# A change to a kernel

A Trainium2 kernel in raw Bass. Each change is traced through the code before it is run; then its result is given, and at the end why.

## The inputs

The reference program's inputs, by name, type and shape:

~~~text
x: float32 [512, 512]
src: int32 [8192]
dst: int32 [8192]
edge_attr_8: float32 [8192, 8]
L0_gnn_Wq: float32 [512, 512]
L0_gnn_bq: float32 [512]
L0_gnn_Wk: float32 [512, 512]
L0_gnn_bk: float32 [512]
L0_gnn_Wv: float32 [512, 512]
L0_gnn_bv: float32 [512]
L0_gnn_Wo: float32 [512, 512]
L0_gnn_bo: float32 [512]
L0_gnn_ln1_g: float32 [512]
L0_gnn_ln1_b: float32 [512]
L0_gnn_ln2_g: float32 [512]
L0_gnn_ln2_b: float32 [512]
L0_gnn_W1: float32 [512, 1024]
L0_gnn_b1: float32 [1024]
L0_gnn_W2: float32 [1024, 512]
L0_gnn_b2: float32 [512]
L1_gnn_W_l: float32 [512, 512]
L1_gnn_b_l: float32 [512]
L1_gnn_W_r: float32 [512, 512]
L1_gnn_gamma: float32 [512]
L1_gnn_beta: float32 [512]
L2_gnn_W1: float32 [512, 1024]
L2_gnn_b1: float32 [1024]
L2_gnn_W2: float32 [1024, 512]
L2_gnn_b2: float32 [512]
L3_gnn_eps: float32 []
L3_gnn_W1: float32 [512, 512]
L3_gnn_b1: float32 [512]
L3_gnn_W2: float32 [512, 512]
L3_gnn_b2: float32 [512]
L3_gnn_gamma: float32 [512]
L3_gnn_beta: float32 [512]
~~~

## The kernel

This version passes the check below. Parts that the changes do not touch are left out, as marked.

~~~python
from collections import namedtuple
from contextlib import ExitStack
import concourse.bass as bass
from concourse import mybir
ALU = mybir.AluOpType
ACT = mybir.ActivationFunctionType
AX = mybir.AxisListType
F32 = mybir.dt.float32
F32R = mybir.dt.float32r
BF16 = mybir.dt.bfloat16
F16 = mybir.dt.float16
I32 = mybir.dt.int32
U16 = mybir.dt.uint16
P = 128
N = 512
D = 512
# ... lines 17 to 21 left out
NT = N // P
# ... lines 23 to 31 left out
assert NT * TAKEN + NT * LEFT == N and LEFT * NT <= BW and NBK == NT * BLOCKS + 1
SLOTS = 100
GROUP = 4
NG = SLOTS // GROUP
RING = 2
ACC = 4
STAGES = 3
FIXED = SLOTS - GROUP
MAX_TRIPS = -(-(ET * NBK - FIXED) // GROUP)
# ... lines 41 to 49 left out
COLS = {}
for _name, _tiles in (("bq", NT), ("bk", NT), ("ln1_g", NT), ("ln1_b", NT), ("ln2_g", NT), ("ln2_b", NT),
                      ("b1_0", FT), ("b_l", NT), ("gamma1", NT), ("beta1", NT), ("b1_2", FT), ("b1_3", NT)):
    COLS[_name] = (sum(t for _, t in COLS.values()), _tiles)
N_COLS = sum(t for _, t in COLS.values())
ROWS = ("bv", "bo", "b2_0", "b2_2", "b2_3", "gamma3", "beta3")
Place = namedtuple("Place", ("full", "rounded"))
def gnn_kernel(nc, x, src, dst, bias, eps, cols, rows, wq, wk, wv, wo, w1_0, w2_0,
               wl_t, wr_t, w1_2, w2_2, w1_3t, w2_3t, out):
    ctx = ExitStack()
    with ctx:
        def sb(name, shape, dt=F32):
            return ctx.enter_context(nc.sbuf_tensor(name, shape, dt))
        def sb_rounded(name, shape):
            at = nc.sbuf_base
            assert at % 32 == 0
# ... lines 66 to 68 left out
        def k_major(w):
            return w.rearrange("(k p) n -> p k n", p=P)
# ... lines 71 to 74 left out
        t_sb, t_sb_r = sb_rounded("t_sb", [P, NT, N])
# ... lines 76 to 81 left out
        wslot, wslot_r = sb_rounded("wslot", [P, 4, NT, D])
# ... lines 83 to 87 left out
        ident_b = sb("ident_b", [P, P], BF16)
        before = sb("before", [P, P])
        loop_i = sb("loop_i", [P, P])
        ones = sb("ones", [P, P])
        picked = sb("picked", [P, 2, SLOTS])
        slot1 = sb("slot1", [P, SLOTS])
# ... lines 94 to 100 left out
        rows_u = sb("rows_u", [1, SLOTS], U16)
# ... lines 102 to 123 left out
        steps = rcnt_sb[:, 0:1 + SLOTS]
# ... lines 125 to 128 left out
        for name, words in (("mask", SLOTS * BW), ("bias", HP * P), ("src", P), ("dst", P), ("low", P),
                            ("hot", SLOTS), ("pick", 2 * SLOTS), ("order", 2 * ET)):
# ... lines 131 to 133 left out
        att_b = cuts["bias"].rearrange("p (h e) -> p h e", h=HP)
# ... lines 135 to 149 left out
        wp = wslot_r[:, 3, :, :].rearrange("p t n -> p (t n)")[:, 0:SLOTS * 2 * KW].rearrange(
            "p (s a k) -> p s a k", a=2, k=KW)
        st_ring = c1_r[:, :, :].rearrange("p t n -> p (t n)")[:, 0:RING * GROUP * 2 * BROWS].rearrange(
            "p (g a w k) -> p g a w k", g=RING, w=BW, k=KW)
        hot_ring = wide_r[:, 0:RING * GROUP, :].rearrange("p (g s) n -> p g s n", g=RING)
        c2 = wslot[:, 0, :, :]
        by_head = big[:, :, :].rearrange("p (t k) n -> p t k n", k=KW)
        counts = by_head[:, :, H, :]
        warm = ident_b[:, :].unsqueeze(1).broadcast_to([P, N // P, P])
        no_edge = t_sb
        q_hi, q_lo, k_lo = x_sb_r, q_t_r, k_t_r
        k_hi = wslot_r[:, 0, :, :]
# ... lines 162 to 168 left out
        t_at = both(lambda a: a[:, :, :], t_sb, t_sb_r)
# ... lines 170 to 173 left out
        t_lo = both(lambda a: a[:, 3, :, :], wslot, wslot_r)
        wide_at = both(lambda a: a[:, :, :], wide, wide_r)
        wide_lo = both(lambda a: a[:, 1:3, :, :].rearrange("p s t n -> p (s t) n"), wslot, wslot_r)
        c1_hi, c1_lo = both(lambda a: a[:, :, :], q_t, q_t_r), both(lambda a: a[:, :, :], k_t, k_t_r)
        c2_hi = t_lo
        c2_lo = both(lambda a: a[:, 0, :, :], wslot, wslot_r)
# ... lines 180 to 183 left out
        def colp(name, t):
            a, _ = COLS[name]
            return col[:, a + t:a + t + 1]
# ... lines 187 to 189 left out
        bank = [acc[:, i * N:(i + 1) * N] for i in range(ACC)]
        bank += [ctx.enter_context(nc.psum_tensor(f"bank{i}", [P, N], F32)) for i in range(ACC, 8)]
        S = {name: sem(name) for name in (
            "x_in0", "x_in1", "x_in2", "x_in3", "src_in", "dst_in", "bias_in", "cols_in", "rows_in", "eps_in",
            "wq_in", "wk_in", "wv_in",
            "wo_in", "w1_0_in", "w1_0_hi", "w1_0_lo", "w2_0_in", "w2_0_hi", "w2_0_lo", "w_lr_in", "w_lr_hi",
            "w_lr_lo", "w1_2_in", "w1_2_hi", "w1_2_lo", "w2_2_in", "w2_2_hi", "w2_2_lo", "w_3_in", "w_3_hi",
            "w_3_lo", "hi_scalar", "lo_vector", "wo_hi", "wo_lo", "base_ready",
            "rcnt_ready", "dinv_ready", "c1_parts_ready", "loops_added", "c2_hi_ready", "mean_ready",
            "out_done", "vector_order", "scalar_order", "pool_order", "consts", "tables",
            "eps_column", "ln_var", "ln_std", "ln_coef", "h_ready", "z_ready",
            "bias_top", "bias_turned", "bias_column", "bias_spread", "bias_low", "lows_mm", "lows_ready", "weights_exp", "turned", "t_ready",
# ... lines 202 to 209 stand in the diff
            "agg2_mm", "agg2_ready", "gcn1_mm", "gcn1_ready", "gcn2_mm", "gcn2_ready", "agg2b_mm", "agg3_mm",
            "agg3_ready", "gin1_mm", "gin1_ready", "gin2_mm", "b2_rows", "out_ready")}
        parts, made = {}, {"hi_scalar": 0, "lo_vector": 0}
        for name, tiles in (("att", NT), ("ff_in", NT), ("ff_mid", FT), ("h1", NT), ("h1_t", NT), ("mean", NT), ("y", NT),
                            ("gcn_in", NT), ("gcn_mid", FT), ("gcn_out", NT), ("h3", NT), ("gin_in", NT),
                            ("gin_mid", NT)):
            hi_by, lo_by = "scalar", "vector"
            hi_by, lo_by = "hi_" + hi_by, "lo_" + lo_by
# ... lines 218 to 227 stand in the diff
            if b == NBK - 1:
                return [((t, slice(TAKEN, P)), t * LEFT, LEFT) for t in range(NT)]
            first = b % BLOCKS
            return [((b // BLOCKS, slice(first, first + (BW - 1) * BLOCKS + 1, BLOCKS)), 0, BW)]
        def blocks_out(k, b):
            return 16 * sum(len(block_parts(i)) for i in range(k, b, STAGES))
        block = ctx.enter_context(nc.Block())
        @block.sync
        def _(sp):
# ... lines 237 to 245 stand in the diff
                    sp.dma_start(by_head[nodes, t, :, :],
                                 stage[first * KW:(first + n) * KW, b % STAGES, :]
                                 ).then_inc(S[f"b_out{b % STAGES}"], 16)
            for k in range(STAGES):
                sp.wait_ge(S[f"b_out{k}"], blocks_out(k, NBK))
            sp.sem_inc(S["b_ready"], 1)
            sp.wait_ge(S["weights_read"], 2)
            sp.dma_start(wslot[:, 3, :, :], k_major(wo)).then_inc(S["wo_in"], 16)
            for n in range(1, len(ROWS)):
                sp.dma_start(row_bc[:, n, :], rows[n:n + 1, :].partition_broadcast(P)
                             ).then_inc(S["rows_in"], 16)
            sp.wait_ge(S["st_mm"], UNITS)
            sp.dma_start(c2, counts).then_inc(S["c2_in"], 16)
            for t in range(NT):
                sp.dma_start(x_sb[:, t, :], x[t * P:(t + 1) * P, :]).then_inc(S["x_again"], 16)
            sp.wait_ge(S["c2_in"], 16)
            sp.wait_ge(S["pv_mm"], 2 * NT)
            def load(name, matrix, half=None):
# ... lines 264 to 268 left out
                sp.dma_start(to, k_major(matrix)).then_inc(S[name + "_in"], 16)
            load("w1_0", w1_0)
            load("w2_0", w2_0)
            sp.wait_ge(S["ff1_mm"], FT)
            load("w_lr", wl_t, 0)
            load("w_lr", wr_t, 1)
            sp.wait_ge(S["ff2_mm"], NT)
            load("w1_2", w1_2)
            sp.wait_ge(S["lin1_mm"], NT)
            load("w2_2", w2_2)
            sp.wait_ge(S["gcn1_mm"], FT)
            load("w_3", w1_3t, 0)
            load("w_3", w2_3t, 1)
            for t in range(NT):
                sp.wait_ge(S["out_ready"], t + 1)
                sp.dma_start(out[t * P:(t + 1) * P, :], z_sb[:, t, :]).then_inc(S["out_done"], 16)
            sp.wait_ge(S["out_done"], 16 * NT)
        @block.gpsimd
        def _(pool):
            nc.gpsimd.iota(steps[:, :], [[1, 1 + SLOTS]], base=0, channel_multiplier=0,
# ... lines 289 to 312 left out
        def _(act):
            act.dma_start(idx_dst, dst.rearrange("(t p) -> t p", p=P)).then_inc(S["dst_in"], 16)
            act.dma_start(att_b, bias).then_inc(S["bias_in"], 16)
# ... lines 316 to 319 left out
            def ln_std(n, t):
                act.wait_ge(S["ln_var"], n * NT + t + 1)
                nc.scalar.activation(std[:, t:t + 1], mv[:, t, 1:2], ACT.Sqrt, bias=eps_c[:, 0:1]
                                     ).then_inc(S["ln_std"], 1)
            def twice(name, t, whole, hi, source, function, done, between=None, **kw):
                nc.scalar.activation(hi.rounded[:, t, :], source, function, **kw).then_inc(S[parts[name][0]], 1)
# ... lines 326 to 328 left out
            def ln_relu_parts(n, name, whole, hi, done, ahead=False):
                for t in range(NT):
# ... lines 331 to 333 left out
                    twice(name, t, whole, hi, x_sb[:, t, :], ACT.Relu, done,
                          between=(lambda: ln_std(n, t + 1)) if ahead and t < NT - 1 else None,
                          bias=shift[:, t:t + 1], scale=rstd[:, t:t + 1])
            def ln_relu(n, to, done):
                for t in range(NT):
                    ln_std(n, t)
                    act.wait_ge(S["ln_coef"], n * NT + t + 1)
                    nc.scalar.activation(to[:, t, :], x_sb[:, t, :], ACT.Relu, bias=shift[:, t:t + 1],
                                         scale=rstd[:, t:t + 1]).then_inc(S[done], 1)
            def weight_hi(name, q):
                part = slice(q * FT // 4, (q + 1) * FT // 4)
                lo, hi = weights[name]
                nc.scalar.copy(hi.rounded[:, part, :], lo.full[:, part, :]).then_inc(S[name + "_hi"], 1)
            def to_t(done, banks, to=t_sb, gain=None, offset=None):
                for t in range(NT):
                    act.wait_ge(S["turned"], done + t + 1)
                    kw = {}
                    if gain:
                        kw = dict(bias=colp(offset, t), scale=colp(gain, t))
                    nc.scalar.activation(to[:, t, :], bank[banks + t][:, :], ACT.Identity, **kw
# ... lines 354 to 356 left out
            def ln_stds(n):
                act.wait_ge(S["ln_var"], n * NT + NT)
                nc.scalar.activation(std[:, :], mv[:, :, 1], ACT.Sqrt, bias=eps_c[:, 0:1]).then_inc(S["ln_std"], NT)
            nc.scalar.activation(std[:, 0:1], eps_c[:, :], ACT.Exp).then_inc(S["scalar_order"], 1)
            for t in range(2):
                act.wait_ge(S[f"x_in{t}"], 16)
                nc.scalar.activation(h_sb[:, t, :], x_sb[:, t, :], ACT.Identity, accum_out=x_sums[:, t:t + 1]
# ... lines 364 to 367 left out
            for t in range(2):
                nc.scalar.activation(h_sb[:, t, :], x_sb[:, t, :], ACT.Square, bias=x_means[:, t:t + 1],
# ... lines 370 to 374 left out
            for h in range(HP):
                nc.scalar.activation(att_b[:, h, :], att_b[:, h, :], ACT.Exp, bias=bmax_all[:, h:h + 1]
# ... lines 377 to 382 left out
            for t in range(NT):
                nc.scalar.activation(h_sb[:, t, :], x_sb[:, t, :], ACT.Relu, bias=shift[:, t:t + 1],
                                     scale=rstd[:, t:t + 1]).then_inc(S["h_ready"], 1)
            act.wait_ge(S["weights_mm"], 1)
            for q in range(2):
                from_pe = bank[6 + q][:, 0:4 * SLOTS].rearrange("p (h s) -> p s h", h=4)
                nc.scalar.copy(wp[:, 0:SLOTS, 0, 4 * q:4 * q + 4], from_pe).then_inc(S["w_hi"], 1)
            ln_stds(1)
            act.wait_ge(S["ln_coef"], 2 * NT)
            for t in (2, 3):
                nc.scalar.activation(z_sb[:, t, :], h_sb[:, t, :], ACT.Identity, bias=shift[:, t:t + 1],
                                     scale=rstd[:, t:t + 1]).then_inc(S["z_scalar"], 1)
            act.wait_ge(S["cols_in"], 16)
            def z_turned(t):
                act.wait_ge(S["turned"], t + 1)
                nc.scalar.activation(t_sb[:, t, :], bank[Z_BANKS[t]][:, :], ACT.Identity, bias=colp("ln1_b", t),
                                     scale=colp("ln1_g", t)).then_inc(S["t_ready"], 1)
# ... lines 400 to 410 left out
            for b in range(NBK):
                if b % 8 == 0:
                    _, pairs_end = nc.values_load_multi_w_load_instructions(
# ... lines 414 to 420 left out
                if b >= NBK - ACC:
                    act.sem_inc(S["evacuated"], 1)
                else:
                    nc.scalar.copy(a, zero_c[0:BROWS, :].broadcast_to([BROWS, N])).then_inc(S["evacuated"], 1)
            nc.scalar.activation(std[:, 0:1], zero_c[:, :], ACT.Exp).then_inc(S["scalar_order"], 1)
# ... lines 426 to 431 stand in the diff
            for n in range(UNITS):
                if n == 1:
                    counts_out(2)
                    counts_out(3)
                for a in range(2):
                    i, h = 2 * n + a, 2 * (n % 4) + a
                    e = held_e[:, i % HELD, :]
# ... lines 439 to 444 stand in the diff
            for t in range(NT):
                nc.scalar.copy(c1_hi.rounded[:, t, :], t_lo.full[:, t, :]).then_inc(S["wo_hi"], 1)
            for t in range(NT):
                act.wait_ge(S["turned"], NT + t + 1)
                hi_part("att", t, t_at, bank[t][:, :])
            act.wait_ge(S["deg_parts"], NT)
            nc.scalar.activation(dinv_c[:, :], deg[:, :], ACT.Sqrt, bias=1.0).then_inc(S["deg_std"], 1)
# ... lines 452 to 458 left out
            for t in range(NT):
                act.wait_ge(S["turned"], 2 * NT + t + 1)
                hi_part("ff_in", t, t_at, bank[t][:, :], ACT.Identity, bias=colp("ln2_b", t), scale=colp("ln2_g", t))
            to_t(2 * NT, 0, t_lo.full, "ln2_g", "ln2_b")
            for f in range(FT):
                act.wait_ge(S["ff1_mm"], f + 1)
                twice("ff_mid", f, wide_lo, wide_at, bank[FF1_BANKS[f]][:, :], ACT.Silu, "ff1_ready",
                      bias=colp("b1_0", f))
# ... lines 467 to 480 left out
            for t in range(NT):
                act.wait_ge(S["bn_var"], t + 1)
                nc.scalar.activation(std[:, t:t + 1], mv[:, t, 1:2], ACT.Sqrt, bias=eps_c[:, 0:1]
                                     ).then_inc(S["bn_std"], 1)
                act.wait_ge(S["bn_coef"], t + 1)
                nc.scalar.activation(bn_t[:, t, :], bank[4 + t][:, :], ACT.Relu, bias=shift[:, t:t + 1],
                                     scale=rstd[:, t:t + 1]).then_inc(S["bn_ready"], 1)
            def y_hi(t):
                act.wait_ge(S["ln_coef"], 4 * NT + t + 1)
                hi_part("y", t, spare_at, x_sb[:, t, :], ACT.Relu, bias=shift[:, t:t + 1], scale=rstd[:, t:t + 1])
            def y_whole(t):
                nc.scalar.activation(z_at.full[:, t, :], x_sb[:, t, :], ACT.Relu, bias=shift[:, t:t + 1],
# ... lines 493 to 508 left out
            for f in range(FT):
                act.wait_ge(S["gcn1_mm"], f + 1)
                twice("gcn_mid", f, wide_lo, wide_at, bank[f][:, :], ACT.Relu, "gcn1_ready", bias=colp("b1_2", f))
# ... lines 512 to 518 left out
            for t in range(NT):
                act.wait_ge(S["gin1_mm"], t + 1)
                twice("gin_mid", t, wide_lo, wide_at, bank[4 + t][:, :], ACT.Relu, "gin1_ready", bias=colp("b1_3", t))
# ... lines 522 to 524 left out
        def _(dve):
# ... lines 526 to 530 left out
            def mark(ins):
                order[0] += 1
                ins.then_inc(S["vector_order"], 1)
            def settle():
                dve.wait_ge(S["vector_order"], order[0])
            def split_lo(name, t, whole, hi, lo=None, ready=None):
                hi_by, before_hi, lo_by, _ = parts[name]
# ... lines 538 to 541 left out
                nc.vector.tensor_tensor(to.rounded[:, t, :], whole.full[:, t, :], hi.rounded[:, t, :].bitcast(F32),
                                        ALU.subtract).then_inc(S[lo_by], 1)
            def rest_of(name, t, source, hi, lo, scale=None):
                hi_by, before_hi, lo_by, _ = parts[name]
                dve.wait_ge(S[hi_by], before_hi + t + 1)
                if scale is None:
                    ins = nc.vector.tensor_tensor(lo.rounded[:, t, :], source, hi.rounded[:, t, :].bitcast(F32),
                                                  ALU.subtract)
                else:
                    ins = nc.vector.scalar_tensor_tensor(out=lo.rounded[:, t, :], in0=source, scalar=scale,
                                                         in1=hi.rounded[:, t, :].bitcast(F32), op0=ALU.mult,
                                                         op1=ALU.subtract)
                ins.then_inc(S[lo_by], 1)
            def weight_hi(name, q):
                part = slice(q * FT // 4, (q + 1) * FT // 4)
                lo, hi = weights[name]
                nc.vector.tensor_copy(hi.rounded[:, part, :], lo.full[:, part, :]).then_inc(S[name + "_hi"], 1)
            def weight_lo(name, q, after):
                part = slice(q * FT // 4, (q + 1) * FT // 4)
                lo, hi = weights[name]
                dve.wait_ge(S[name + "_hi"], after)
                nc.vector.tensor_tensor(lo.rounded[:, part, :], lo.full[:, part, :], hi.rounded[:, part, :].bitcast(F32),
# ... lines 564 to 567 left out
            def ln_coef(n, t, divided=False):
                c = slice(t, t + 1)
# ... lines 570 to 575 left out
            def ln_plain(n, t, source):
                dve.wait_ge(S["ln_coef"], n * NT + t + 1)
                nc.vector.tensor_scalar(z_sb[:, t, :], source[:, t, :], rstd[:, t:t + 1], shift[:, t:t + 1],
                                        ALU.mult, ALU.add).then_inc(S["z_ready"], 1)
            nc.vector.memset(eps_c[:, :], LN_EPS).then_inc(S["eps_column"], 1)
            mark(nc.vector.memset(v_sb[:, :, :, DH:DH + 1], 1.0))
            mark(nc.vector.memset(zero_c[:, :], 0.0))
            mark(nc.vector.memset(zero_b[:, :], 0.0))
            mark(nc.vector.memset(ends_u[:, :], 0.0))
            dve.wait_ge(S["tables"], 3)
            mark(nc.vector.tensor_copy(slot1[:, :], steps[:, 1:1 + SLOTS]))
            mark(nc.vector.tensor_single_scalar(high_f, low_f[:, 0:NBK], float(BW - 1), ALU.add))
            dve.wait_ge(S["dst_in"], 16)
            link(nc.vector.tensor_copy(dst_f, idx_dst))
            mark(nc.vector.tensor_reduce(tops[:, 0:1], dst_f, AX.X, ALU.max))
# ... lines 591 to 595 left out
            nc.vector.tensor_tensor(upto, before[0:ET, 0:ET], ident[0:ET, 0:ET], ALU.add
                                    ).then_inc(S["meets_ready"], 1)
            mark(nc.vector.tensor_copy(ident_b[:, :], ident[:, :]))
            dve.wait_ge(S["lows_mm"], 1)
            nc.vector.tensor_scalar(low_b, bank[5][0:NBK, 0:P], -1.0, 1.0, ALU.mult, ALU.add).then_inc(S["lows_ready"], 1)
# ... lines 601 to 613 left out
            mark(nc.vector.tensor_copy(src_f, idx_src))
            dve.wait_ge(S["ends_mm"], 1)
            mark(nc.vector.tensor_copy(ends[:, :], bank[4][0:NBK, ENDS:ENDS + 2]))
            mark(nc.vector.tensor_copy(ends_row[:, 0:NBK], bank[4][0:1, ENDS + 2:ENDS + 2 + NBK]))
# ... lines 618 to 621 left out
            settle()
            mark(nc.vector.scalar_tensor_tensor(out=order_f.rearrange("p (a t) -> p a t", a=2),
# ... lines 624 to 626 left out
                                                op0=ALU.add, op1=ALU.mult))
# ... lines 628 to 636 left out
            def slot_picks(r, base, c):
                def column(first):
                    return slice(first + c.start, first + c.stop)
                dve.wait_ge(S["slots_mm"], r + 1)
                for a in range(2):
                    half = slice(a * ET, (a + 1) * ET)
# ... lines 643 to 645 left out
                nc.vector.tensor_single_scalar(rows_u[:, c], bank[4][0:1, column(NEEDS)], float(NBK + 1),
                                               ALU.add).then_inc(S["rows_ready"], 1)
            def slot_masks(c):
                n = c.stop - c.start
                return nc.vector.tensor_tensor(
                    mask[:, c, :, :], steps[:, 1:1 + BW].unsqueeze(1).unsqueeze(1).broadcast_to([P, n, 2, BW]),
                    picked[:, 1, c].unsqueeze(2).unsqueeze(3).broadcast_to([P, n, 2, BW]), ALU.is_equal)
            def slot_weights(count, c):
                dve.wait_ge(S["w_hi"], 2)
                for q in range(2):
                    from_pe = bank[6 + q][:, 0:4 * SLOTS].rearrange("p (h s) -> p s h", h=4)[:, c, :]
# ... lines 657 to 664 left out
            whole, early = slice(0, SLOTS), slice(0, RING * GROUP)
            later, chunk = slice(RING * GROUP, SLOTS), slice(FIXED, SLOTS)
            next_masks, last_masks = slice(RING * GROUP, 6 * GROUP), slice(6 * GROUP, SLOTS)
            def slot_columns(r, base, c):
                dve.wait_ge(S["picks_mm"], r + 1)
                step(base + 2, nc.vector.tensor_copy(
                    picked[:, :, c], bank[5][:, 0:2 * SLOTS].rearrange("p (a s) -> p a s", a=2)[:, :, c]))
# ... lines 672 to 677 left out
            def left_sides(u, s0):
                c = slice(s0, s0 + GROUP)
# ... lines 680 to 682 left out
                        [P, 2 * GROUP, BW, KW]),
                    wp[:, c, :, :].bitcast(F32).rearrange("p s a k -> p (s a) k").unsqueeze(2).broadcast_to(
                        [P, 2 * GROUP, BW, KW]), ALU.mult).then_inc(S["built"], 1)
            def build(g, u, s0, freed=None):
                one_hots(u, s0, freed=freed)
                left_sides(u, s0)
# ... lines 689 to 699 stand in the diff
                else:
                    ins = nc.vector.tensor_tensor(v_sb[:, t, :, 0:DH],
                                                  bank[4 + t][:, :].rearrange("p (h d) -> p h d", h=H),
                                                  rowp("bv").rearrange("p (h d) -> p h d", h=H), ALU.add)
                ins.then_inc(S["qkv_ready"], 1)
            settle()
# ... lines 706 to 708 left out
            nc.vector.tensor_scalar(bmax_all[:, 0:HP], bank[6][:, P:P + HP], -1.0, W_SHIFT, ALU.mult, ALU.add
# ... lines 710 to 731 left out
            link(nc.vector.tensor_scalar(rounds_f[:, :], ends_row[:, NBK - 1:NBK], float(GROUP - 1 - FIXED),
                                         float(GROUP), ALU.add, ALU.max))
            link(nc.vector.tensor_copy(pairs_i[:, :], rounds_f[:, :]))
            mark(nc.vector.tensor_single_scalar(rounds_i[:, :], pairs_i[:, :], GROUP.bit_length() - 1,
                                                ALU.logical_shift_right))
            nc.vector.tensor_single_scalar(ends_u[:, 0:NBK], ends_row[:, 0:NBK], 1.0, ALU.add
                                           ).then_inc(S["ends_ready"], 1)
            dve.wait_ge(S["cols_in"], 16)
            dve.wait_ge(S["bv_in"], 16)
            settle()
            dve.wait_ge(S["ends_ready"], 1)
            trips = dve.value_load(rounds_i[0:1, 0:1], min_val=1, max_val=MAX_TRIPS)
            for g in range(RING, NG - 1):
# ... lines 745 to 751 stand in the diff
            with nc.vector.Fori(0, trips) as j:
                build(NG - 1, 0, FIXED, j * GROUP + (FIXED - RING * GROUP))
                at = j * 6 + 9
                dve.wait_ge(S["built"], j + NG)
                step(at + 1, nc.vector.tensor_single_scalar(slot1[:, chunk], slot1[:, chunk], float(GROUP), ALU.add))
                slot_table(j + 1, at + 1, chunk)
                slot_picks(j + 1, at + 1, chunk)
                slot_columns(j + 1, at + 1, chunk)
                step(at + 4, slot_masks(chunk), False)
# ... lines 761 to 767 stand in the diff
                nc.vector.tensor_scalar(no_edge[:, m, :], source, 0.0, NO_EDGE, ALU.is_equal, ALU.mult
                                        ).then_inc(S["no_edge_ready"], 1)
            def lowest(n):
                m = n // 4
                dve.wait_ge(S["st_mm"], n + 1)
                dve.wait_ge(S["no_edge_ready"], m + 1)
                for a in range(2):
                    i, h = 2 * n + a, 2 * (n % 4) + a
                    if i >= HELD:
                        dve.wait_ge(S["e_turned"], i - HELD + 1)
                    nc.vector.tensor_tensor_reduce(
                        out=held_e[:, i % HELD, :], in0=bank[2 * (n % 2) + a][:, :], in1=no_edge[:, m, :],
                        scale=-DH ** -0.5, scalar=HIGHEST, op0=ALU.add, op1=ALU.min,
                        accum_out=low_col[:, m, h:h + 1]).then_inc(S["lows_found"], 1)
            def weigh(n):
                m = n // 4
                for a in range(2):
                    h = 2 * (n % 4) + a
                    dve.wait_ge(S["e_turned"], 2 * n + a + 1)
# ... lines 787 to 801 left out
                                        ident[:, :].unsqueeze(1).broadcast_to([P, NT, P]),
                                        column[:, :].unsqueeze(2).broadcast_to([P, NT, P]), ALU.mult
                                        ).then_inc(S["deg_diag"], 1)
            def wo_lo(t):
                dve.wait_ge(S["wo_hi"], t + 1)
                nc.vector.tensor_tensor(t_lo.rounded[:, t, :], t_lo.full[:, t, :],
# ... lines 808 to 818 stand in the diff
                    normalise(n // 2 - 1)
                if n in (5, 7, 9, 11):
                    t = n // 2 - 2
                    nc.vector.tensor_reduce(deg[:, t:t + 1], counts[:, t, :], AX.X, ALU.add
                                            ).then_inc(S["deg_parts"], 1)
                if n == 13:
# ... lines 825 to 830 left out
                if n in (6, 8, 10, 12):
                    mark(nc.vector.tensor_tensor(h_sb[:, n // 2 - 3, :], h_sb[:, n // 2 - 3, :], rowp("bo"), ALU.add))
            settle()
# ... lines 834 to 842 left out
            for t in range(NT + 1):
                if t < NT:
                    dve.wait_ge(S["wo_mm"], t + 1)
                    link(nc.vector.tensor_tensor(h_sb[:, t, :], bank[4 + t][:, :], h_sb[:, t, :], ALU.add))
# ... lines 847 to 858 left out
            for f in range(FT):
                dve.wait_ge(S["ff1_ready"], f + 1)
                split_lo("ff_mid", f, wide_lo, wide_at)
                if f < 2:
                    for t in (2 * f, 2 * f + 1):
                        link(nc.vector.tensor_tensor(h_sb[:, t, :], h_sb[:, t, :], rowp("b2_0"), ALU.add))
                        if t == 0:
                            dve.wait_ge(S["x_again"], 16 * NT)
                        mark(nc.vector.tensor_tensor(h_sb[:, t, :], h_sb[:, t, :], x_sb[:, t, :], ALU.add))
                elif f < 6:
                    weight_lo("w2_0", f - 2, f - 1)
            settle()
# ... lines 871 to 875 left out
            for t in range(NT):
                dve.wait_ge(S["ff2_mm"], t + 1)
                link(nc.vector.tensor_tensor(x_sb[:, t, :], bank[4 + t][:, :], h_sb[:, t, :], ALU.add))
# ... lines 879 to 896 left out
            for t in range(NT):
                d = slice(t * P, (t + 1) * P)
                mark(nc.vector.tensor_tensor(c1[:, t, d], c1[:, t, d], ident[:, :], ALU.add))
            settle()
            for t in range(NT):
                d = slice(t * P, (t + 1) * P)
                mark(nc.vector.tensor_copy(c1_hi.rounded[:, t, d], c1[:, t, d]))
            settle()
            for t in range(NT):
                d = slice(t * P, (t + 1) * P)
                nc.vector.tensor_tensor(c1_lo.rounded[:, t, d], c1[:, t, d], c1_hi.rounded[:, t, d].bitcast(F32),
                                        ALU.subtract).then_inc(S["loops_added"], 1)
            for t in range(NT):
                mark(nc.vector.tensor_tensor(x_sb[:, t, :], x_sb[:, t, :], h_sb[:, t, :], ALU.add))
            settle()
            def bn_coefs(t):
                c = slice(t, t + 1)
# ... lines 914 to 917 left out
                link(nc.vector.scalar_tensor_tensor(out=bn_mean[:, c], in0=mv[:, t, 0:1], scalar=colp("b_l", t),
                                                    in1=colp("b_l", t), op0=ALU.add, op1=ALU.subtract))
# ... lines 920 to 922 left out
                link(nc.vector.tensor_tensor(rstd[:, c], rstd[:, c], colp("gamma1", t), ALU.mult))
                nc.vector.scalar_tensor_tensor(out=shift[:, c], in0=rstd[:, c], scalar=bn_mean[:, c],
                                               in1=colp("beta1", t), op0=ALU.mult, op1=ALU.add
                                               ).then_inc(S["bn_coef"], 1)
            def add_column(c):
                dve.wait_ge(S["back_mm"], c + 1)
                d = slice(c * P, (c + 1) * P)
                return nc.vector.tensor_tensor(x_sb[:, :, d], bank[c][:, :].rearrange("p (t n) -> p t n", t=NT),
                                               x_sb[:, :, d], ALU.add)
            def half_stats(t, half):
                return nc.vector.bn_stats(stats2[:, t, half, :], x_sb[:, t, half * (D // 2):(half + 1) * (D // 2)])
            def add_last(t):
                dve.wait_ge(S["back_mm"], NT + t)
                d = slice(D - P, D)
                return nc.vector.tensor_tensor(x_sb[:, t, d], bank[LAST_BANKS[t]][:, 0:P], x_sb[:, t, d], ALU.add)
# ... lines 938 to 946 left out
            mark(add_column(0))
            bn_coefs(2)
            link(add_column(1))
            for t in (0, 1):
                mark(half_stats(t, 0))
            bn_coefs(3)
            add_column(2).then_inc(S["third_added"], 1)
            for t in (2, 3):
                mark(half_stats(t, 0))
            dve.wait_ge(S["third_added"], 1)
            link(add_last(0))
            for t in range(NT):
                ln_moments(t)
                if t < NT - 1:
                    mark(add_last(t + 1))
                ln_coef(4, t, divided=True)
                if t < NT - 1:
                    settle()
# ... lines 965 to 981 left out
            link(nc.vector.tensor_single_scalar(gin_c[:, :], gin_c[:, :], 1.0, ALU.add))
            link(nc.vector.tensor_scalar(loop_i[:, :], ident[:, :], gin_c[:, 0:1], None, ALU.mult))
            dve.wait_ge(S["c2_in"], 16)
            for t in range(NT):
                d = slice(t * P, (t + 1) * P)
                mark(nc.vector.tensor_tensor(c2[:, t, d], c2[:, t, d], loop_i[:, :], ALU.add))
            settle()
# ... lines 989 to 1000 left out
            for t in range(NT + 1):
                if t < NT:
                    dve.wait_ge(S["agg2b_mm"], t + 1)
                    link(nc.vector.scalar_tensor_tensor(out=h_sb[:, t, :], in0=bank[4 + t][:, :],
                                                        scalar=dinv_c[:, t:t + 1], in1=rowp("b2_2"), op0=ALU.mult,
                                                        op1=ALU.add))
                    link(nc.vector.scalar_tensor_tensor(out=x_sb[:, t, :], in0=h_sb[:, t, :], scalar=0.0,
                                                        in1=x_sb[:, t, :], op0=ALU.max, op1=ALU.add))
# ... lines 1009 to 1013 left out
            for t in range(NT):
                mark(nc.vector.tensor_tensor(x_sb[:, t, :], x_sb[:, t, :], rowp("beta3"), ALU.add))
            settle()
# ... lines 1017 to 1025 left out
            for t in range(NT):
                c = slice(t, t + 1)
# ... lines 1028 to 1031 left out
                mark(nc.vector.scalar_tensor_tensor(out=z_sb[:, t, :], in0=bank[t][:, :], scalar=mv[:, t, 0:1],
# ... lines 1033 to 1035 left out
                nc.vector.scalar_tensor_tensor(out=z_sb[:, t, :], in0=z_sb[:, t, :], scalar=rstd[:, c],
                                               in1=x_sb[:, t, :], op0=ALU.mult, op1=ALU.add
                                               ).then_inc(S["out_ready"], 1)
        @block.tensor
        def _(pe):
            def tile(ap, t):
                return ap[:, t * P:(t + 1) * P]
# ... lines 1043 to 1056 left out
            def halves(hi, lo, n=NT):
                return [(hi.rounded[:, k, :], lo.rounded[:, k, :]) for k in range(n)]
# ... lines 1059 to 1061 left out
            def product_by_row(banks, lhs, rhs, ready, done):
                terms = list(zip(lhs, rhs))
                for n, (a, r) in enumerate(terms):
                    pe.wait_ge(*ready[n][0])
                    for i in range(2):
                        for m, b in enumerate(banks):
                            nc.tensor.matmul(bank[b][:, :], tile(a[0], m), r[i], start=(n == 0 and i == 0), stop=False)
                for m, b in enumerate(banks):
                    for n, (a, r) in enumerate(terms):
# ... lines 1071 to 1075 left out
            def product_in_parts(banks, lhs, rhs, ready, done, group=1, weight_lo=None, second=None, started=False,
                                 by_tile=0, free={}):
                terms = list(zip(lhs, rhs))
                def highs(m):
                    if second and m == NT:
                        pe.wait_ge(*second)
                    for k, (a, r) in enumerate(terms):
# ... lines 1083 to 1086 left out
                for k, (a, r) in enumerate(terms if by_tile else ()):
# ... lines 1088 to 1094 left out
                for m, b in enumerate(banks):
# ... lines 1096 to 1099 left out
                    for k, (a, r) in enumerate(terms):
# ... lines 1101 to 1106 left out
            def keep_warm(b, n):
                for _ in range(n):
                    nc.tensor.matmul(bank[b][:, :].rearrange("p (a n) -> p a n", a=N // P), ident_b[:, :], warm, start=True, stop=True)
            def weight(name, n=FT):
                pe.wait_ge(S[name + "_hi"], 4)
                lo, hi = weights[name]
                if n == NT:
                    lo, hi = (Place(*(v.rearrange("p (k a) n -> p k (a n)", a=2) for v in a)) for a in (lo, hi))
                return halves(hi, lo, n)
            def product(banks, lhs, rhs, done, ready=None, base=0):
                for m, b in enumerate(banks):
                    for k, (a, r) in enumerate(zip(lhs, rhs)):
# ... lines 1119 to 1125 left out
            lo, hi = (0, 1, 2, 3), (4, 5, 6, 7)
# ... lines 1127 to 1141 left out
                pe.wait_ge(S["bias_top"], 1)
                nc.tensor.transpose(bank[6][0:HP, 0:P], bmax[:, 0:HP], ident[:, :]).then_inc(S["bias_turned"], 1)
            def bias_spread():
                pe.wait_ge(S["bias_column"], 1)
                for a in range(2):
                    last = nc.tensor.matmul(bank[6][a * ET:(a + 1) * ET, P:P + HP],
# ... lines 1148 to 1154 stand in the diff
                pe.sem_inc(S["pair_steps"], 1)
                nc.tensor.matmul(bank[4][:, column(PICK)], order_f,
# ... lines 1157 to 1162 stand in the diff
                nc.tensor.matmul(bank[5][:, column(SLOTS)], low_b, slot_hot[:, c], start=False, stop=True
                                 ).then_inc(S["picks_mm"], 1)
                pe.wait_ge(S["weights_exp"], HP)
                if type(r) is not int:
                    pe.wait_ge(S["rows_ready"], r + 1)
                for h in range(HP):
                    if type(r) is int:
                        to = bank[6 + h // 2][:, h % 2 * 2 * SLOTS:(h % 2 + 1) * 2 * SLOTS].rearrange(
# ... lines 1171 to 1188 stand in the diff
                    ins.then_inc(S["qkv_mm"], 1)
            def choices(s0, n=GROUP):
                _, held = nc.values_load_multi_w_load_instructions(
                    rows_u[0:1, s0:s0 + n], engines=[mybir.EngineType.PE], min_val=1, max_val=NBK + 1,
                    skip_runtime_bounds_check_because="a block's number plus one, made on the chip from a table")
                return held
# ... lines 1195 to 1203 left out
            def zeros(banks):
                for b in banks:
                    last = nc.tensor.matmul(bank[b].rearrange("p (a n) -> p a n", n=P),
                                            zero_b[:, 0:1].broadcast_to([P, P]), warm, start=True, stop=True)
# ... lines 1208 to 1212 left out
            pair_table(0, slice(0, SLOTS))
# ... lines 1214 to 1218 left out
            for i, t in enumerate((0, 2, 1, 3)):
# ... lines 1220 to 1224 left out
            for g in range(NG - 1):
                pairs(g, g % RING, held[GROUP * (g % 2):GROUP * (g % 2 + 1)])
# ... lines 1227 to 1229 left out
                    pe.wait_ge(S["weights_read"], 1)
                for n, after in enumerate(qkv_group):
                    if after == g:
                        qkv_step(n)
                if g % 2 == 1 and g < NG - 2:
                    held = choices((g + 1) * GROUP, 2 * GROUP)
# ... lines 1236 to 1247 stand in the diff
                    pe.wait_ge(S["lows_found"], 2 * n - 2)
                for i, (left, right) in enumerate(((q_hi, k_hi), (q_hi, k_lo), (q_lo, k_hi))):
                    for a in range(2):
                        r = slice(a * DH, (a + 1) * DH)
                        last = nc.tensor.matmul(bank[2 * (n % 2) + a][:, :], left[r, k, m * P:(m + 1) * P],
                                                right[r, k, :], start=(i == 0), stop=(i == 2))
                last.then_inc(S["st_mm"], 1)
            def e_turn(n):
                for a in range(2):
                    i = 2 * n + a
                    pe.wait_ge(S["e_ready"], i + 1)
                    if i == 0:
                        pe.wait_ge(S["c1_ready"], 2)
                    if i >= 2:
                        pe.wait_ge(S["p_ready"], i - 1)
                    for t in range(NT):
                        last = nc.tensor.transpose(tile(bank[4 + a], t), tile(held_e[:, i % HELD, :], t), ident[:, :])
                    last.then_inc(S["e_turned"], 1)
            def weighted(n):
                m, half = n // 4, n % 4 // 2
                pe.wait_ge(S["p_ready"], 2 * n + 2)
                if n == 0:
                    pe.wait_ge(S["c1_ready"], NT)
                if n >= 4 and n % 2 == 0:
                    pe.wait_ge(S["att_ready"], n // 2 - 1)
                for a in range(2):
                    h = 2 * (n % 4) + a
                    o = bank[6 + half][:, (h % 4) * (DH + 1):(h % 4 + 1) * (DH + 1)]
                    for t in range(NT):
                        last = nc.tensor.matmul(o, by_head[:, t, h, m * P:(m + 1) * P], v_sb[:, t, h, :],
                                                start=(t == 0), stop=(t == NT - 1))
                if n % 2 == 1:
                    last.then_inc(S["pv_mm"], 1)
            pe.wait_ge(S["staged"], NBK)
            def counts_turn(c):
# ... lines 1283 to 1301 stand in the diff
                    weighted(n - 1)
            pe.wait_ge(S["lows_found"], 2 * UNITS)
            for t in range(NT):
                pe.wait_ge(S["att_ready"], 2 * NT - 1 if t == NT - 1 else 2 * t + 2)
                for c in range(NT):
                    if t == NT - 1 and c == NT // 2:
# ... lines 1308 to 1314 left out
            product_in_parts(hi, halves(t_at, c1_lo), halves(c1_hi, t_lo), reads("att"), "wo_mm", group=2)
# ... lines 1316 to 1325 left out
            product_in_parts(hi, halves(wide_at, wide_lo, FT), weight("w2_0"), reads("ff_mid", FT), "ff2_mm",
# ... lines 1327 to 1382 left out
            product_by_row(hi, halves(spare_at, z_at), halves(c1_hi, c1_lo), reads("y"), "agg2_mm")
            product_in_parts(lo + hi, weight("w1_2", NT), halves(t_at, t_lo), reads("gcn_in"), "gcn1_mm",
# ... lines 1385 to 1388 left out
            product_in_parts(hi, halves(c1_hi, c1_lo), halves(spare_at, z_at), reads("gcn_out"), "agg2b_mm")
# ... lines 1390 to 1392 left out
            product_in_parts(hi, w_3[:NT], halves(spare_at, z_at), reads("gin_in"), "gin1_mm",
# ... lines 1394 to 1399 left out
def kernel(**inputs):
# ... lines 1401 to 1408 left out
    arrays = {
# ... lines 1410 to 1416 left out
        "wq": g["L0_gnn_Wq"], "wk": g["L0_gnn_Wk"], "wv": g["L0_gnn_Wv"], "wo": g["L0_gnn_Wo"],
# ... lines 1418 to 1432 left out
~~~

## The check

Each version is built for the chip and then run in the instruction-level simulator with its race detector on. The run must end, and the outputs must be finite and agree with the reference within bounds. A version can fail by a data race, a semaphore race, a deadlock, NaN or inf, wrong values, a read of memory that it has not written, or a refusal by the build. The simulator fills memory that was never written with NaN and refuses most reads of bytes that still belong to an earlier tile.

## Change 1, to the kernel above

~~~diff
--- before.py
+++ after.py
@@ -202,8 +202,8 @@
             "x_sums", "z_scalar", "w_hi", "pick_zeros", "meets_ready", "ranks_mm", "ranks_ready", "ends_mm", "ends_ready", "rounds_ready", "slots_ready", "slots_mm",
             "picks_ready", "rows_ready", "picks_mm", "weights_mm", "weights_read", "round_steps", "built", "pair_mm", "pair_steps",
             "evacuated", "staged", "b_out0", "b_out1", "b_out2", "c2_in", "qkv_mm",
-            "qkv_ready",
-            "c1_ready", "no_edge_ready", "bv_in", "b_ready", "qk_steps", "st_mm", "lows_found", "e_ready", "e_turned",
+            "qkv_ready", "late_hi",
+            "c1_ready", "no_edge_ready", "bv_in", "b_ready", "st_mm", "lows_found", "e_ready", "e_turned",
             "p_ready", "pv_mm", "x_again", "att_ready", "wo_mm", "ff1_mm",
             "ff1_ready", "ff2_mm", "deg_mm", "deg_diag", "deg_parts", "deg_std", "third_added", "loop_steps", "c2_turned", "c2_ready",
             "agg1_mm", "lin1_mm", "bn_var", "bn_std", "bn_coef", "bn_ready", "back_mm", "y_ready",
@@ -218,10 +218,10 @@
             parts[name] = (hi_by, made[hi_by], lo_by, made[lo_by])
             made[hi_by] += tiles
             made[lo_by] += tiles
-        qkv_group = [g for g, steps in enumerate([7, 4, 3] + [2] * 13 + [0, 2, 0, 2, 0, 2, 0] + [2]) for _ in range(steps)]
+        qkv_group = [g for g, steps in enumerate([4] + [2] * 15 + [1] * 6) for _ in range(steps)]
         Z_BANKS = (3, 0, 4, 5)
-        LAST_V = range(3 * NT - 2, 3 * NT)
-        assert qkv_group[NT * LAST_V[0] - 1] + RING < NG - 1
+        LATE = range(3 * NT - 2, 3 * NT)
+        assert len(qkv_group) == NT * LATE[0] and qkv_group[-1] + RING < NG - 1
         chunk_w = bank[4][:, 0:H * GROUP]
         def block_parts(n):
             b = NBK - 1 - n
@@ -237,9 +237,9 @@
             for t in range(NT):
                 sp.dma_start(x_sb[:, t, :], x[t * P:(t + 1) * P, :]).then_inc(S[f"x_in{t}"], 16)
             sp.dma_start(wslot[:, 0, :, :], k_major(wq)).then_inc(S["wq_in"], 16)
-            sp.dma_start(wslot[:, 1, :, :], k_major(wk)).then_inc(S["wk_in"], 16)
             sp.dma_start(wslot[:, 2, :, :], k_major(wv)).then_inc(S["wv_in"], 16)
             sp.dma_start(row_bc[:, 0, :], rows[0:1, :].partition_broadcast(P)).then_inc(S["bv_in"], 16)
+            sp.dma_start(wslot[:, 1, :, :], k_major(wk)).then_inc(S["wk_in"], 16)
             for b in range(NBK):
                 sp.wait_ge(S["staged"], b + 1)
                 for (t, nodes), first, n in block_parts(b):
@@ -426,6 +426,11 @@
             def counts_out(t):
                 act.wait_ge(S["c2_turned"], t + 1)
                 nc.scalar.copy(c1[:, t, :], bank[4 + t][:, :]).then_inc(S["c1_ready"], 1)
+            def late_hi(n):
+                t = n % NT
+                act.wait_ge(S["qkv_mm"], n + 1)
+                nc.scalar.activation(k_hi[:, t, :], bank[4 + t][:, :], ACT.Identity, bias=colp("bk", t)
+                                     ).then_inc(S["late_hi"], 1)
             counts_out(1)
             act.wait_ge(S["no_edge_ready"], 1)
             counts_out(0)
@@ -439,6 +444,9 @@
                     act.wait_ge(S["lows_found"], i + 1)
                     nc.scalar.activation(e, e, ACT.Exp, bias=low_col[:, n // 4, h:h + 1], scale=-1.0
                                          ).then_inc(S["e_ready"], 1)
+                if n == 0:
+                    late_hi(LATE[0])
+                    late_hi(LATE[1])
             def hi_part(name, t, hi, source, function=ACT.Copy, **kw):
                 nc.scalar.activation(hi.rounded[:, t, :], source, function, **kw).then_inc(S[parts[name][0]], 1)
             act.wait_ge(S["wo_in"], 16)
@@ -689,11 +697,14 @@
             def qkv_out(n):
                 t = n % NT
                 dve.wait_ge(S["qkv_mm"], n + 1)
-                if n < 2 * NT:
+                if n < NT or n >= 2 * NT:
                     b = colp("bq" if n < NT else "bk", t)
                     hi, lo = (q_hi, q_lo) if n < NT else (k_hi, k_lo)
-                    nc.vector.tensor_scalar(hi[:, t, :], bank[4 + t][:, :], b, None, ALU.add).then_inc(S["qk_steps"], 1)
-                    dve.wait_ge(S["qk_steps"], n + 1)
+                    if n in LATE:
+                        dve.wait_ge(S["late_hi"], n - LATE[0] + 1)
+                    else:
+                        mark(nc.vector.tensor_scalar(hi[:, t, :], bank[4 + t][:, :], b, None, ALU.add))
+                        settle()
                     ins = nc.vector.scalar_tensor_tensor(out=lo[:, t, :], in0=bank[4 + t][:, :], scalar=b,
                                                          in1=hi[:, t, :].bitcast(F32), op0=ALU.add,
                                                          op1=ALU.subtract)
@@ -745,7 +756,7 @@
                 build(g, g % RING, g * GROUP, (g - RING) * GROUP)
                 if g == RING + 1:
                     step(9, slot_masks(last_masks))
-                for n in range(LAST_V[0]):
+                for n in range(LATE[0]):
                     if qkv_group[(n + 1) * NT - 1] + RING == g:
                         qkv_out(n)
             settle()
@@ -761,7 +772,6 @@
                 dve.wait_ge(S["weights_mm"], j + 2)
                 chunk_weights(at + 4)
             dve.sem_inc(S["weights_read"], 1)
-            qkv_out(LAST_V[0])
             def edges_out(m):
                 source = bank[4][:, :] if m == 0 else c1[:, m, :]
                 dve.wait_ge(*((S["c2_turned"], 1) if m == 0 else (S["c1_ready"], 2 if m == 1 else m + 1)))
@@ -808,11 +818,14 @@
                                         c1_hi.rounded[:, t, :].bitcast(F32), ALU.subtract).then_inc(S["wo_lo"], 1)
             edges_out(0)
             lowest(0)
-            qkv_out(LAST_V[1])
             for n in range(UNITS):
                 if n + 1 < UNITS:
                     lowest(n + 1)
+                if n == 0:
+                    qkv_out(LATE[0])
                 weigh(n)
+                if n == 0:
+                    qkv_out(LATE[1])
                 if n < 3:
                     edges_out(n + 1)
                 if n >= 2 and n % 2 == 0:
@@ -1148,7 +1161,7 @@
                                             top_c[:, a:a + 1].broadcast_to([HP, ET]), ident[0:HP, 0:HP],
                                             start=True, stop=True)
                 last.then_inc(S["bias_spread"], 1)
-            def pair_table(r, c):
+            def pair_table(r, c, meanwhile=None):
                 def column(first):
                     return slice(first + c.start, first + c.stop)
                 pe.wait_ge(S["slots_ready"], r + 1)
@@ -1157,6 +1170,8 @@
                                  slot_hot[:, c], start=True, stop=True)
                 nc.tensor.matmul(bank[4][0:1, column(NEEDS)], need_c[:, :], slot_hot[:, c], start=True, stop=True
                                  ).then_inc(S["slots_mm"], 1)
+                if meanwhile:
+                    meanwhile()
                 pe.wait_ge(S["picks_ready"], r + 1)
                 nc.tensor.matmul(bank[5][:, column(0)], src_f, pick[0:ET, c], start=True, stop=True)
                 nc.tensor.matmul(bank[5][:, column(SLOTS)], dst_f, pick[0:ET, c], start=True, stop=False)
@@ -1171,18 +1186,16 @@
                             "p (a s) -> p a s", a=2)[:, :, c]
                     else:
                         to = chunk_w[:, h * 2 * GROUP:(h + 1) * 2 * GROUP].rearrange("p (a s) -> p a s", a=2)
-                        nc.tensor.matmul(bank[4][:, P:].rearrange("p (a n) -> p a n", n=P), ident_b[:, :],
-                                         warm[:, 1:, :], start=True, stop=True)
                     last = nc.tensor.matmul(to, att_b[:, h, :], pick2[:, :, c], start=True, stop=True)
                 last.then_inc(S["weights_mm"], 1)
             qkv = [(bank[4 + t], tile(wslot[:, 0, k, :], t), t_sb[:, k, :], k) for t in range(NT) for k in range(NT)]
+            qkv += [(bank[4 + t], tile(t_sb[:, k, :], t), wslot[:, 2, k, :], k) for t in range(NT) for k in range(NT)]
             qkv += [(bank[4 + t], tile(wslot[:, 1, k, :], t), t_sb[:, k, :], k) for t in range(NT) for k in range(NT)]
-            qkv += [(bank[4 + t], tile(t_sb[:, k, :], t), wslot[:, 2, k, :], k) for t in range(NT) for k in range(NT)]
             def qkv_step(n):
                 to, left, right, k = qkv[n]
                 if n % (NT * NT) == 0:
-                    pe.wait_ge(S[("wq_in", "wk_in", "wv_in")[n // (NT * NT)]], 16)
-                if k == 0 and n >= NT * NT:
+                    pe.wait_ge(S[("wq_in", "wv_in", "wk_in")[n // (NT * NT)]], 16)
+                if k == 0 and NT * NT <= n < NT * LATE[0]:
                     pe.wait_ge(S["qkv_ready"], n // NT - NT + 1)
                 ins = nc.tensor.matmul(to[:, :], left, right, start=(k == 0), stop=(k == NT - 1))
                 if k == NT - 1:
@@ -1236,12 +1249,15 @@
                 if g == 2:
                     pe.wait_ge(S["ends_ready"], 1)
                     trips = pe.value_load(rounds_i[0:1, 0:1], min_val=1, max_val=MAX_TRIPS)
+            def first_late():
+                for n in LATE:
+                    qkv_step(NT * n)
             with nc.tensor.Fori(0, trips) as j:
                 pe.wait_ge(S["rows_ready"], j + 1)
                 pe.sem_inc(S["pair_steps"], 1)
                 pairs(j + (NG - 1), 0, choices(FIXED))
-                pe.wait_ge(S["qkv_ready"], LAST_V[0])
-                pair_table(j + 1, slice(FIXED, SLOTS))
+                pe.wait_ge(S["qkv_ready"], LATE[0])
+                pair_table(j + 1, slice(FIXED, SLOTS), meanwhile=first_late)
             def scores(n):
                 m, k = n // 4, n % 4
                 if n >= 2:
@@ -1283,19 +1299,25 @@
                 for t in range(NT):
                     last = nc.tensor.transpose(tile(bank[4 + c], t), tile(counts[:, t, :], c), ident[:, :])
                 last.then_inc(S["c2_turned"], 1)
-            scores(0)
+            for n in LATE:
+                qkv_step(NT * n + 1)
             pe.wait_ge(S["b_ready"], 1)
             pe.wait_ge(S["weights_read"], 2)
             counts_turn(0)
+            counts_turn(1)
+            scores(0)
             scores(1)
-            counts_turn(1)
+            for k in (2, 3):
+                qkv_step(NT * LATE[0] + k)
             for n in range(UNITS + 1):
                 if n < UNITS:
                     e_turn(n)
                 if n == 0:
-                    pe.wait_ge(S["qkv_ready"], 3 * NT)
-                    counts_turn(2)
-                    counts_turn(3)
+                    for k in (2, 3):
+                        qkv_step(NT * LATE[1] + k)
+                if n < 2:
+                    pe.wait_ge(S["qkv_ready"], LATE[n] + 1)
+                    counts_turn(2 + n)
                 if n + 2 < UNITS:
                     scores(n + 2)
                 if n >= 1:
~~~

### Trace

1. The hunks, in order.
 - Semaphores: `late_hi` added, `qk_steps` removed.
 - `qkv_group` becomes `[4] + [2] * 15 + [1] * 6`. `LAST_V` becomes `LATE = range(10, 12)`, with a new assert.
 - SP: the `wk` load (wslot 1) moves after the `wv` and `bv` loads.
 - ACT: `late_hi(n)` reads bank 6 or 7, writes `k_hi[:, 2]` or `k_hi[:, 3]` and increments `late_hi`. It is called twice at the end of unit n == 0.
 - DVE `qkv_out`: the tile order is now q, v, k. For LATE tiles the hi part comes from ACT; otherwise `mark`/`settle` is used.
 - DVE group loop: the bound is `LATE[0]`. `qkv_out(LAST_V[0])` after the trips loop is dropped. The LATE `qkv_out` calls move into unit 0 of the `UNITS` loop.
 - PE: `pair_table` gets `meanwhile`, and the warm matmul into bank 4 goes. The `qkv` list is reordered, and so are the waits.
 - PE: `first_late` runs in the trips loop (banks 6, 7, k = 0).
 - PE tail: late steps k = 1 precede the turns, then `counts_turn(0)`, `counts_turn(1)`, `scores(0)`, `scores(1)` and LATE[0] steps 2 and 3. In the loop, LATE[1] steps 2 and 3 follow `e_turn(0)`, and `counts_turn(2 + n)` runs for n < 2.

2. Do the counts close? The list sums to 4 + 30 + 6 = 40 = NT * 10, over groups 0 to 21, and 21 + RING = 23 < 24, so the assert holds. DVE emits n = 0 at g = 2 (index 3 is in group 0). It emits n = 4 at g = 10 (index 19 is in group 8), n = 8 at g = 19 (index 35 is in group 17) and n = 9 at g = 23 (index 39 is in group 21). All lie in `range(RING, NG - 1)`, so ten tiles are drained before the trips loop.

3. Is bank reuse ordered for tiles 4 to 9? `pe.wait_ge(S["qkv_ready"], n // NT - NT + 1)` gives 1 for tile 4 (bank 4, last held by tile 0) and 6 for tile 9 (bank 5, last held by tile 5). Tiles 10 and 11 skip that wait, but the trips loop has `pe.wait_ge(S["qkv_ready"], LATE[0])`, which is 10. Banks 6 and 7 were last held by tiles 6 and 7, which need 7 and 8. Ordered.

4. Does repeating `first_late` on every trip spoil a sum? `qkv_step(40)` and `qkv_step(44)` have k = 0 and `start=True`. The Trainium skill's PSUM page says such a matmul clears the written bits of its bank over the quadrants it writes and overwrites the data. On the chip, a second trip therefore rewrites the same k = 0 term. In-loop weights use `chunk_w` in bank 4 and picks use bank 5; turns 0 and 1 use banks 4 and 5, and scores use banks 0 to 3. Nothing else starts a group in 6 or 7 before k = 3. No semaphore increments on these steps, so trip count does not disturb `qkv_mm`.

5. Are the moved operands still intact? `no_edge = t_sb`, and the late steps read all of `t_sb[:, k, :]`. `edges_out(0)` writes `t_sb[:, 0]` after `c2_turned` >= 1. That comes from `counts_turn(0)`, which follows both tiles' k = 0 and k = 1 on PE; the skill's tensor page has matmuls complete in program order. `edges_out(1)` is issued after `qkv_out(11)`, which waits `qkv_mm` >= 12, so every late read of `t_sb` is done. `wk` in wslot 1 is covered by `wk_in` at step 32, since `("wq_in", "wv_in", "wk_in")` matches the new order. `bv_in` is waited by DVE before the group loop. `k_hi` lies over `wq`; DVE writes it first for tile 8, after `qkv_mm` >= 9, when all q steps are done.

6. Do ACT and DVE meet in bank 6 or 7? DVE waits `late_hi` >= 1 or 2 before reading that bank, and ACT waits `qkv_mm` >= 11 or 12 before it reads. `counts_turn(2)` into bank 6 waits `qkv_ready` >= 11, and `counts_turn(3)` into bank 7 waits 12. Both readers are finished by then. `scores(2)` and `scores(3)` follow those same waits, so their `k_hi` and `k_lo` tiles exist. `late_hi` writes SBUF `k_hi` from PSUM with ACT, a legal placement.

7. Unit 0, engine by engine. PE does late k = 1, `counts_turn(0)`, `counts_turn(1)` (`c2_turned` = 2), `scores(0)`, `scores(1)` (`st_mm` = 2) and LATE[0] steps 2, 3 (`qkv_mm` = 11). DVE does `edges_out(0)` and `lowest(0)` (`lows_found` = 2). ACT does `counts_out(1)`, waits `no_edge_ready`, does `counts_out(0)` (`c1_ready` = 2), then two exps (`e_ready` = 2). PE `e_turn(0)` needs `e_ready` 1 and 2 and `c1_ready` 2: met. ACT `late_hi(10)` runs. PE's LATE[1] steps make `qkv_mm` = 12, and `late_hi(11)` runs. DVE does `lowest(1)`, `qkv_out(10)`, `weigh(0)` and `qkv_out(11)`, so `qkv_ready` = 12. No cycle in unit 0.

8. PE continues with n == 0: `pe.wait_ge(S["qkv_ready"], LATE[n] + 1)` waits 11, then `counts_turn(2 + n)` is `counts_turn(2)`. Its `last.then_inc(S["c2_turned"], 1)` makes `c2_turned` = 3. `scores(2)` waits `lows_found` >= 2, which is met.

9. PE, n == 1. The loop body begins `if n < UNITS: e_turn(n)`, so `e_turn(1)` is issued first. With a = 0, i = 2 and `pe.wait_ge(S["e_ready"], i + 1)` asks for 3. Only afterwards does `if n < 2:` reach `counts_turn(3)`, the fourth increment of `c2_turned`.

10. Who makes `e_ready` 3? Only the ACT exp in the unit loop increments it, twice per unit; unit 0 supplied 2. ACT unit 1 opens with the unchanged lines `if n == 1: counts_out(2)` and `counts_out(3)`, before its `for a in range(2)` exps. `counts_out(2)` waits `c2_turned` >= 3: met. `counts_out(3)` runs `act.wait_ge(S["c2_turned"], t + 1)`, that is 4. So ACT holds at 4 with `e_ready` = 2.

11. Can anything else break that wait? `c2_turned` is incremented only in `counts_turn`, which has now run for c = 0, 1 and 2. The fourth call is behind `e_turn(1)` on PE. PE's wait is for `e_ready` 3, whose producer is behind `counts_out(3)` on ACT. Each holds the other. In the old text both `counts_turn(2)` and `counts_turn(3)` stood under `if n == 0`, before `e_turn(1)`, so ACT saw 4. DVE cannot help: it increments neither semaphore.

12. Remaining places, briefly. The removed warm matmul wrote bank 4 columns from P only as filler, and no wait was tied to it. `qk_steps` has no remaining wait in the printed lines; its replacement `mark`/`settle` runs only in the unrolled groups, outside the trips loop, so its count is fixed.

13. Weighing: the re-ordered tiles, banks and aliases close on their waits. The PE/ACT cycle in steps 9 to 11 does not depend on timing or data, since both queues hold fixed program order. The forecast is a deadlock at unit 1: ACT waiting for `c2_turned` 4, PE waiting for `e_ready` 3. No earlier fault was found.

Verdict before the run: it deadlocks (chance of passing: 3 in 100).

### Result

The version deadlocked.

~~~text
DeadlockException: Deadlock detected!
simulate(): machine quiescent with 20 timeline(s) still parked — deadlock:
  core 0 I-1303: parked on SemWait { wait: SyncWait { sync_type: semaphore, id: 202, ant_name: Some("e_turned"), wait_mode: sem_ge_imm, wait_value: Some(3), wait_reg: None }, receive_overhead_ns: 7 }
  core 0 I-161: parked on SemWait { wait: SyncWait { sync_type: semaphore, id: 199, ant_name: Some("st_mm"), wait_mode: sem_ge_imm, wait_value: Some(16), wait_reg: None }, receive_overhead_ns: 0 }
  core 0 I-3687: parked on SemWait { wait: SyncWait { sync_type: semaphore, id: 201, ant_name: Some("e_ready"), wait_mode: sem_ge_imm, wait_value: Some(3), wait_reg: None }, receive_overhead_ns: 12 }
  core 0 I-5183: parked on SemWait { wait: SyncWait { sync_type: semaphore, id: 96, ant_name: Some("barrier_Pool_Activation_PE_DVE_SP_gather"), wait_mode: sem_ge_imm, wait_value: Some(4), wait_reg: None }, receive_overhead_ns: 8 }
  core 0 I-552: parked on SemWait { wait: SyncWait { sync_type: semaphore, id: 217, ant_name: Some("c2_turned"), wait_mode: sem_ge_imm, wait_value: Some(4), wait_reg: None }, receive_overhead_ns: 8 }
[cut]
~~~

## Trying a fix

Steps 9 to 11 found it: `I-3687` waits for `e_ready` 3 in `e_turn(1)`, and `I-552` for `c2_turned` 4 in `counts_out(3)`. A repair needs the unit 1 exps ahead of `counts_out(3)`; moving that copy to unit 2 keeps the later `counts_turn(3)`.

~~~diff
--- before.py
+++ after.py
@@ -436,7 +436,6 @@
             counts_out(0)
             for n in range(UNITS):
-                if n == 1:
-                    counts_out(2)
-                    counts_out(3)
+                if n in (1, 2):
+                    counts_out(n + 1)
                 for a in range(2):
                     i, h = 2 * n + a, 2 * (n % 4) + a
~~~

Unit 1 now needs only `c2_turned` 3 before its exps, so `e_turn(1)` passes and `counts_turn(3)` supplies 4 to unit 2. `weighted(0)` waits for `c1_ready` 4, which comes at the start of ACT unit 2, before any wait on later PE work. `edges_out(2)` and `edges_out(3)` still receive 3 and 4. Banks 6 and 7 stay protected. A hidden race in the late tiles or a fault in left-out lines remains the main risk. Chance of passing: 88 in 100.

The patched version passed the check.

The run confirms that the cycle is gone and that no later wait or race stops the simulator; the patched version was not run on a chip. The patch cures the fault and keeps both late turns. It puts the copy of turn 3 behind unit 1's exps; `weighted(0)` already stood behind them, since PE issues `e_turn(1)` first and that waits for `e_ready` 3 and 4. "A repair needs" is too strong: `counts_turn(3)` could instead go ahead of `e_turn(1)` on PE.

## Why change 1 failed

The deciding rule is the code's wait order: two in-order queues that each hold the other's awaited increment behind their own wait never move. Before the change, both turns stood under `if n == 0`, ahead of `e_turn(1)`. A chip would hang too (not run): the Trainium skill's PSUM page calls the ScalarE queue strict FIFO and has matmuls in program order.

The trace in hindsight. The forecast was right, by the real cause. Steps 9 and 10 decided it, and both hold.

Recounted: 4 + 30 + 6 = 40 steps, tile 9 drained at g = 23, `c2_turned` 3 after `counts_turn(2)`, two `e_ready` increments from unit 0.

Step 7 passes over the value of `HELD`, which is left out, when it lets `lowest(1)` through; the result shows that DVE got as far as a wait for `e_turned` 3. The pass of the patched version supports steps 2 to 6 in the simulator only, and only for the trips that it ran. The trace named no second fault, and the run showed none.

To carry over. When a producer's call is moved to a later trip of a loop, compare the consumer engine's order in that same trip: a consumer that waits for it before the work that the producer's engine needs first closes a cycle.
